# Expert-weight splitter: deeper raw and cut rings, and a second pass that starts from the pieces still resident in SBUF

A Trainium2 kernel in raw Bass, reviewed for correctness before it was run.

## The reference

~~~python
import numpy as np
import jax
import jax.numpy as jnp
def _softmax(x, axis=-1):
    return jax.nn.softmax(x, axis=axis)
def _gelu(x):
    return jax.nn.gelu(x, approximate=True)
def _silu(x):
    return jax.nn.silu(x)
def _sigmoid(x):
    return jax.nn.sigmoid(x)
def _layernorm(x, axis=-1, eps=1e-05):
    m = jnp.mean(x, axis=axis, keepdims=True)
    v = jnp.var(x, axis=axis, keepdims=True)
    return (x - m) / jnp.sqrt(v + eps)
def _scatter_add(tgt, idx, src, axis=0):
    return tgt.at[idx].add(src)
def _segment_sum(src, seg, n):
    return jax.ops.segment_sum(src, seg, n)
kernel_name = 'mk_hybrid_d1_jaxref_r8_614759'
def setup_inputs(seed: int=0):
    np.random.seed(seed)
    _w = jnp.asarray
    def _L0_attn_a_setup():
        import jax, jax.numpy as jnp
        import numpy as np
        HEAD_NUM = 16
        key = jax.random.key(seed)
        ks = jax.random.split(key, 9)
        B, S, D = (4, 256, 128)
        def xavier(k, shape):
            limit = jnp.sqrt(6.0 / (shape[0] + shape[1]))
            return jax.random.uniform(k, shape, jnp.float32, -limit, limit)
        return {'x': jax.random.normal(ks[0], (B, S, D), jnp.float32), 'Wq': xavier(ks[1], (D, D)), 'bq': jnp.zeros((D,), jnp.float32), 'Wk': xavier(ks[2], (D, D)), 'bk': jnp.zeros((D,), jnp.float32), 'Wv': xavier(ks[3], (D, D)), 'bv': jnp.zeros((D,), jnp.float32), 'Wo': xavier(ks[4], (D, D)), 'bo': jnp.zeros((D,), jnp.float32)}
    _L0_attn_a_in = _L0_attn_a_setup()
    def _L0_attn_b_setup():
        import jax, jax.numpy as jnp
        import numpy as np
        B, S, DIM = (2, 256, 128)
        H, W = (16, 32)
        HD = DIM // H
        SCALE = HD ** (-0.5)
        key = jax.random.key(seed)
        ks = jax.random.split(key, 9)
        std = DIM ** (-0.5)
        return {'x': jax.random.normal(ks[0], (B, S, DIM), dtype=jnp.float32), 'Wq': jax.random.normal(ks[1], (DIM, DIM), dtype=jnp.float32) * std, 'bq': jnp.zeros((DIM,), dtype=jnp.float32), 'Wk': jax.random.normal(ks[2], (DIM, DIM), dtype=jnp.float32) * std, 'bk': jnp.zeros((DIM,), dtype=jnp.float32), 'Wv': jax.random.normal(ks[3], (DIM, DIM), dtype=jnp.float32) * std, 'bv': jnp.zeros((DIM,), dtype=jnp.float32), 'Wo': jax.random.normal(ks[4], (DIM, DIM), dtype=jnp.float32) * std, 'bo': jnp.zeros((DIM,), dtype=jnp.float32)}
    _L0_attn_b_in = _L0_attn_b_setup()
    def _L0_ffn_setup():
        import jax, jax.numpy as jnp
        import numpy as np
        from jax import lax
        HIDDEN = 128
        INTER = 64
        E = 64
        K = 6
        G = 8
        TG = 4
        NSH = 2
        ISH = INTER * NSH
        def _moe_forward(hidden_states, gate_w, gate_bias, eg_w, eu_w, ed_w, sg_w, su_w, sd_w):
            B, S, H = hidden_states.shape
            x = hidden_states.reshape(-1, H)
            T = x.shape[0]
            shared = jax.nn.silu(x @ sg_w.T) * (x @ su_w.T) @ sd_w.T
            logits = x @ gate_w.T
            scores = jax.nn.sigmoid(logits) + gate_bias
            group_scores = scores.reshape(T, G, E // G).max(axis=-1)
            _, sel_groups = lax.top_k(group_scores, TG)
            group_mask = jnp.zeros((T, G), scores.dtype).at[jnp.arange(T)[:, None], sel_groups].set(1.0)
            mask = jnp.repeat(group_mask, E // G, axis=1)
            masked_scores = scores * mask
            topk_w, topk_i = lax.top_k(masked_scores, K)
            topk_w = topk_w / (topk_w.sum(axis=-1, keepdims=True) + 1e-08)
            comb = jnp.zeros((T, E), x.dtype).at[jnp.arange(T)[:, None], topk_i].add(topk_w)
            h = jax.nn.silu(jnp.einsum('th,eih->eti', x, eg_w)) * jnp.einsum('th,eih->eti', x, eu_w)
            routed = jnp.einsum('eti,ehi,te->th', h, ed_w, comb)
            return (shared + routed).reshape(B, S, H)
        key = jax.random.key(seed)
        ks = jax.random.split(key, 9)
        s = 0.02
        return {'hidden_states': jax.random.normal(ks[0], (1, 128, HIDDEN), jnp.float32), 'gate_w': jax.random.normal(ks[1], (E, HIDDEN), jnp.float32) * s, 'gate_bias': jnp.zeros((E,), jnp.float32), 'eg_w': jax.random.normal(ks[2], (E, INTER, HIDDEN), jnp.float32) * s, 'eu_w': jax.random.normal(ks[3], (E, INTER, HIDDEN), jnp.float32) * s, 'ed_w': jax.random.normal(ks[4], (E, HIDDEN, INTER), jnp.float32) * s, 'sg_w': jax.random.normal(ks[5], (ISH, HIDDEN), jnp.float32) * s, 'su_w': jax.random.normal(ks[6], (ISH, HIDDEN), jnp.float32) * s, 'sd_w': jax.random.normal(ks[7], (HIDDEN, ISH), jnp.float32) * s}
    _L0_ffn_in = _L0_ffn_setup()
    _d = {'L0_attn_a_x': _L0_attn_a_in['x'], 'L0_attn_a_Wq': _L0_attn_a_in['Wq'], 'L0_attn_a_bq': _L0_attn_a_in['bq'], 'L0_attn_a_Wk': _L0_attn_a_in['Wk'], 'L0_attn_a_bk': _L0_attn_a_in['bk'], 'L0_attn_a_Wv': _L0_attn_a_in['Wv'], 'L0_attn_a_bv': _L0_attn_a_in['bv'], 'L0_attn_a_Wo': _L0_attn_a_in['Wo'], 'L0_attn_a_bo': _L0_attn_a_in['bo'], 'L0_attn_b_Wq': _L0_attn_b_in['Wq'], 'L0_attn_b_bq': _L0_attn_b_in['bq'], 'L0_attn_b_Wk': _L0_attn_b_in['Wk'], 'L0_attn_b_bk': _L0_attn_b_in['bk'], 'L0_attn_b_Wv': _L0_attn_b_in['Wv'], 'L0_attn_b_bv': _L0_attn_b_in['bv'], 'L0_attn_b_Wo': _L0_attn_b_in['Wo'], 'L0_attn_b_bo': _L0_attn_b_in['bo'], 'L0_ffn_gate_w': _L0_ffn_in['gate_w'], 'L0_ffn_gate_bias': _L0_ffn_in['gate_bias'], 'L0_ffn_eg_w': _L0_ffn_in['eg_w'], 'L0_ffn_eu_w': _L0_ffn_in['eu_w'], 'L0_ffn_ed_w': _L0_ffn_in['ed_w'], 'L0_ffn_sg_w': _L0_ffn_in['sg_w'], 'L0_ffn_su_w': _L0_ffn_in['su_w'], 'L0_ffn_sd_w': _L0_ffn_in['sd_w']}
    _x0 = _d['L0_attn_a_x']
    _d['L0_attn_a_x'] = jax.random.normal(jax.random.fold_in(jax.random.key(seed), 1), (2, 1024, 128), dtype=_x0.dtype)
    del _x0
    return _d
def reference(L0_attn_a_x, L0_attn_a_Wq, L0_attn_a_bq, L0_attn_a_Wk, L0_attn_a_bk, L0_attn_a_Wv, L0_attn_a_bv, L0_attn_a_Wo, L0_attn_a_bo, L0_attn_b_Wq, L0_attn_b_bq, L0_attn_b_Wk, L0_attn_b_bk, L0_attn_b_Wv, L0_attn_b_bv, L0_attn_b_Wo, L0_attn_b_bo, L0_ffn_gate_w, L0_ffn_gate_bias, L0_ffn_eg_w, L0_ffn_eu_w, L0_ffn_ed_w, L0_ffn_sg_w, L0_ffn_su_w, L0_ffn_sd_w):
    def _L0_attn_a_ref(x, Wq, bq, Wk, bk, Wv, bv, Wo, bo):
        import jax, jax.numpy as jnp
        import numpy as np
        HEAD_NUM = 16
        B, S, D = x.shape
        H = HEAD_NUM
        hd = D // H
        def proj(W, b):
            return (x @ W.T + b).reshape(B, S, H, hd).transpose(0, 2, 1, 3)
        Q, K, V = (proj(Wq, bq), proj(Wk, bk), proj(Wv, bv))
        scale = 1.0 / jnp.sqrt(jnp.float32(hd))
        scores = jnp.einsum('bhqd,bhkd->bhqk', Q, K) * scale
        attn = jax.nn.softmax(scores, axis=-1)
        out = jnp.einsum('bhqk,bhkd->bhqd', attn, V)
        out = out.transpose(0, 2, 1, 3).reshape(B, S, D)
        return out @ Wo.T + bo
    def _L0_attn_b_ref(x, Wq, bq, Wk, bk, Wv, bv, Wo, bo):
        import jax, jax.numpy as jnp
        import numpy as np
        B, S, DIM = (2, 256, 128)
        H, W = (16, 32)
        HD = DIM // H
        SCALE = HD ** (-0.5)
        b, s, dim = x.shape
        q = (x @ Wq + bq).reshape(b, s, H, HD).transpose(0, 2, 1, 3)
        k = (x @ Wk + bk).reshape(b, s, H, HD).transpose(0, 2, 1, 3)
        v = (x @ Wv + bv).reshape(b, s, H, HD).transpose(0, 2, 1, 3)
        scores = jnp.einsum('bhid,bhjd->bhij', q, k) * SCALE
        i = jnp.arange(s)[:, None]
        j = jnp.arange(s)[None, :]
        valid = (j <= i) & (j >= i - W + 1)
        scores = jnp.where(valid, scores, -jnp.inf)
        attn = jax.nn.softmax(scores, axis=-1)
        out = jnp.einsum('bhij,bhjd->bhid', attn, v)
        out = out.transpose(0, 2, 1, 3).reshape(b, s, dim)
        return out @ Wo + bo
    def _L0_ffn_ref(hidden_states, gate_w, gate_bias, eg_w, eu_w, ed_w, sg_w, su_w, sd_w):
        import jax, jax.numpy as jnp
        import numpy as np
        from jax import lax
        HIDDEN = 128
        INTER = 64
        E = 64
        K = 6
        G = 8
        TG = 4
        NSH = 2
        ISH = INTER * NSH
        def _moe_forward(hidden_states, gate_w, gate_bias, eg_w, eu_w, ed_w, sg_w, su_w, sd_w):
            B, S, H = hidden_states.shape
            x = hidden_states.reshape(-1, H)
            T = x.shape[0]
            shared = jax.nn.silu(x @ sg_w.T) * (x @ su_w.T) @ sd_w.T
            logits = x @ gate_w.T
            scores = jax.nn.sigmoid(logits) + gate_bias
            group_scores = scores.reshape(T, G, E // G).max(axis=-1)
            _, sel_groups = lax.top_k(group_scores, TG)
            group_mask = jnp.zeros((T, G), scores.dtype).at[jnp.arange(T)[:, None], sel_groups].set(1.0)
            mask = jnp.repeat(group_mask, E // G, axis=1)
            masked_scores = scores * mask
            topk_w, topk_i = lax.top_k(masked_scores, K)
            topk_w = topk_w / (topk_w.sum(axis=-1, keepdims=True) + 1e-08)
            comb = jnp.zeros((T, E), x.dtype).at[jnp.arange(T)[:, None], topk_i].add(topk_w)
            h = jax.nn.silu(jnp.einsum('th,eih->eti', x, eg_w)) * jnp.einsum('th,eih->eti', x, eu_w)
            routed = jnp.einsum('eti,ehi,te->th', h, ed_w, comb)
            return (shared + routed).reshape(B, S, H)
        return _moe_forward(hidden_states, gate_w, gate_bias, eg_w, eu_w, ed_w, sg_w, su_w, sd_w)
    x = L0_attn_a_x
    x = x + _L0_attn_a_ref(_layernorm(x, axis=-1), L0_attn_a_Wq, L0_attn_a_bq, L0_attn_a_Wk, L0_attn_a_bk, L0_attn_a_Wv, L0_attn_a_bv, L0_attn_a_Wo, L0_attn_a_bo)
    x = x + _L0_ffn_ref(_layernorm(x, axis=-1), L0_ffn_gate_w, L0_ffn_gate_bias, L0_ffn_eg_w, L0_ffn_eu_w, L0_ffn_ed_w, L0_ffn_sg_w, L0_ffn_su_w, L0_ffn_sd_w)
    x = x + _L0_attn_b_ref(_layernorm(x, axis=-1), L0_attn_b_Wq, L0_attn_b_bq, L0_attn_b_Wk, L0_attn_b_bk, L0_attn_b_Wv, L0_attn_b_bv, L0_attn_b_Wo, L0_attn_b_bo)
    x = x + _L0_ffn_ref(_layernorm(x, axis=-1), L0_ffn_gate_w, L0_ffn_gate_bias, L0_ffn_eg_w, L0_ffn_eu_w, L0_ffn_ed_w, L0_ffn_sg_w, L0_ffn_su_w, L0_ffn_sd_w)
    return x
_drawn_inputs = setup_inputs
def setup_inputs(seed=0):
    import zlib
    import numpy as np
    out = dict(_drawn_inputs(seed))
    spreads = {'L0_attn_a_bq': (0.0, 0.658),
     'L0_attn_a_bk': (0.0, 0.8),
     'L0_attn_a_bv': (0.0, 0.1),
     'L0_attn_a_bo': (0.0, 0.1),
     'L0_attn_b_bq': (0.0, 0.338),
     'L0_attn_b_bk': (0.0, 0.8),
     'L0_attn_b_bv': (0.0, 0.1),
     'L0_attn_b_bo': (0.0, 0.1),
     'L0_ffn_gate_bias': (0.0, 0.8)}
    factors = {'L0_ffn_gate_w': 8.0,
     'L0_ffn_eg_w': 8.0,
     'L0_ffn_eu_w': 8.0,
     'L0_ffn_ed_w': 8.0,
     'L0_ffn_sg_w': 5.27,
     'L0_ffn_su_w': 5.257,
     'L0_ffn_sd_w': 5.229}
    for name, (base, spread) in spreads.items():
        noise = np.random.default_rng([zlib.crc32(name.encode()), seed]).standard_normal(out[name].shape)
        drawn = base * np.exp(spread * noise) if base else spread * noise
        out[name] = jnp.asarray(drawn.astype(out[name].dtype))
    for name, factor in factors.items():
        out[name] = (out[name] * factor).astype(out[name].dtype)
    return out
~~~

## The kernel before

This version passed the check below.

Parts that the change does not touch are left out, as marked.

~~~python
from contextlib import ExitStack
import concourse.bass as bass
from concourse import mybir
F32 = mybir.dt.float32
BF16 = mybir.dt.bfloat16
F16 = mybir.dt.float16
I32 = mybir.dt.int32
U32 = mybir.dt.uint32
ACT = mybir.ActivationFunctionType
ALU = mybir.AluOpType
AX = mybir.AxisListType
P = 128
B, S, C = 2, 1024, 128
NT = B * S // P
TB = S // P
H, HD = 16, 8
HG = 4
G = H // HG
NG = B * G
CH = 512
NC = B * S // CH
SLOTS = 6
RUNS = ((0, 3, 0, 0), (3, 2, 0, 1), (5, 1, 0, 2))
STORES = 16 * 2 * G
LOADS = 16 * 2 * len(RUNS)
SR = SLOTS * HD
MAXROW = 64
VW = 32
WIN = 32
BAND = P + WIN
BARRED = -1e30
EPS = 1e-5
SCALE = float(HD) ** -0.5
class Env:
    pass
def semaphore(nc, env, name):
    env.semaphores.append(nc.alloc_semaphore(name))
# ... lines 38 to 42 left out
def layer_norm(nc, ctx, env, tag):
    sb = lambda n, s: ctx.enter_context(nc.sbuf_tensor(f"{tag}_{n}", s, F32))
# ... lines 45 to 49 left out
    w.tp = [ctx.enter_context(nc.psum_tensor(f"{tag}_tp{i}", [P, CH], F32)) for i in range(2)]
    w.step, w.var_ready, w.sd_ready, w.xn_ready, w.turned, w.copied = (semaphore(nc, env, f"{tag}_{n}") for n in (
        "step", "var_ready", "sd_ready", "xn_ready", "turned", "copied"))
    return w
def norm_vector(dve, env, w):
# ... lines 55 to 59 left out
    dve.wait_ge(w.step, 2 * NT)
    dve.tensor_scalar(w.ve[:, :], w.mv[:, :, 1], EPS, None, ALU.add).then_inc(w.var_ready, 1)
    dve.wait_ge(w.sd_ready, 1)
    dve.reciprocal(w.r0[:, :], w.sd[:, :]).then_inc(w.step, 1)
    dve.wait_ge(w.step, 2 * NT + 1)
    dve.tensor_tensor(w.r1[:, :], w.r0[:, :], w.r0[:, :], ALU.mult).then_inc(w.step, 1)
    dve.wait_ge(w.step, 2 * NT + 2)
    dve.scalar_tensor_tensor(w.r1[:, :], w.r1[:, :], -0.5, w.ve[:, :], ALU.mult, ALU.mult).then_inc(w.step, 1)
    dve.wait_ge(w.step, 2 * NT + 3)
    dve.scalar_tensor_tensor(w.rstd[:, :], w.r1[:, :], 1.5, w.r0[:, :], ALU.add, ALU.mult).then_inc(w.step, 1)
    dve.wait_ge(w.step, 2 * NT + 4)
    for t in range(NT):
        dve.tensor_scalar(w.xn[:, t, :], env.x[:, t, :], w.mv[:, t, 0:1], w.rstd[:, t:t + 1],
                          ALU.subtract, ALU.mult).then_inc(w.xn_ready, 1)
def norm_tensor(pe, env, w):
    for t in range(NT):
# ... lines 76 to 86 left out
def project_qkv(nc, env, tag, first):
    with ExitStack() as ctx:
        sb = lambda n, s, d: ctx.enter_context(nc.sbuf_tensor(f"{tag}_{n}", s, d))
        sem = lambda n: semaphore(nc, env, f"{tag}_{n}")
# ... lines 91 to 93 left out
        HIGH, MID, LOW = (0, 2), (1, 1), (2, 0)
        pq = [ctx.enter_context(nc.psum_tensor(f"{tag}_pq{i}", [P, CH], F32)) for i in range(4)]
        pv = [ctx.enter_context(nc.psum_tensor(f"{tag}_pv{i}", [P, CH], F32)) for i in range(2)]
# ... lines 97 to 101 left out
        ORDER = [(w, c) for b in range(B) for w in range(2) for c in range(b * NC // B, (b + 1) * NC // B)]
        @block.tensor
        def _(pe):
# ... lines 105 to 111 left out
            for n, (w, c) in enumerate(ORDER):
                if n == len(ORDER) // 2:
                    values(0, NT // 2)
                pe.wait_ge(norm.copied, c + 1)
# ... lines 116 to 121 left out
        def _(act):
            norm_scalar(act, env, norm)
            def middle(n):
                w, c = ORDER[n]
                act.wait_ge(rest_ready, n + 1)
                act.copy(part[:, w, MID[w], c * CH:(c + 1) * CH], rest[:, n % 4, :]).then_inc(mid_ready, 1)
            for n, (w, c) in enumerate(ORDER):
                act.wait_ge(mm_done, n + 1)
                if n >= 4:
# ... lines 131 to 135 left out
                if n:
                    middle(n - 1)
            middle(len(ORDER) - 1)
        @block.vector
        def _(dve):
            norm_vector(dve, env, norm)
            def low(n):
                w, c = ORDER[n]
                cs = slice(c * CH, (c + 1) * CH)
                dve.wait_ge(mid_ready, n + 1)
                dve.tensor_tensor(part[:, w, LOW[w], cs], rest[:, n % 4, :], part[:, w, MID[w], cs], ALU.subtract).then_inc(low_ready, 1)
            for n, (w, c) in enumerate(ORDER):
                cs = slice(c * CH, (c + 1) * CH)
                dve.wait_ge(high_ready, n + 1)
                dve.tensor_tensor(rest[:, n % 4, :], full[:, n % 4, :], part[:, w, HIGH[w], cs], ALU.subtract).then_inc(rest_ready, 1)
                if n:
                    low(n - 1)
            low(len(ORDER) - 1)
            for c in range(NC):
                dve.wait_ge(v_done, 4 * (c + 1))
# ... lines 156 to 161 left out
        def _(sp):
            for b in range(B):
                for w in range(2):
                    sp.wait_ge(low_ready, (2 * b + w + 1) * NC // B)
                    for g in range(G):
                        sp.dma_start(env.stack[w, b * G + g].rearrange("s r t -> r s t"),
                                     part[32 * g:32 * g + 32, w, :, b * S:(b + 1) * S]).then_inc(env.stored[b], 16)
                if b == 0:
                    sp.wait_ge(env.stored[0], STORES)
                    sp.wait_ge(env.q_cleared, 3)
                    if first:
                        sp.wait_ge(constants_set, len(ZERO_ROWS) - 4)
                    load_group(sp, env, 0, 0)
        @block.gpsimd
        def _(pool):
            for k in range(3):
                pool.memset(env.qs[k][MAXROW:MAXROW + 3, :, :].bitcast(U32), 0).then_inc(env.q_cleared, 1)
            if first:
# ... lines 180 to 186 left out
                for k in range(3):
                    pool.memset(env.vg[k][:, :, :, :], 1.0).then_inc(constants_set, 1)
                pool.wait_ge(constants_set, 6 + len(ZERO_ROWS) - 4)
def load_group(sp, env, n, k):
    for slot, slots, *part in RUNS:
# ... lines 192 to 194 left out
def attend_full(nc, env, tag):
    STEPS = 2 * TB
    FREE = 2
    FREE_SC = 3
    ONE = 1
    AHEAD = 4
    NS = 4 * STEPS
    with ExitStack() as ctx:
        sb = lambda n, s, d: ctx.enter_context(nc.sbuf_tensor(f"{tag}_{n}", s, d))
        ps = lambda n, s, d: ctx.enter_context(nc.psum_tensor(f"{tag}_{n}", s, d))
        sem = lambda n: semaphore(nc, env, f"{tag}_{n}")
# ... lines 206 to 221 left out
        LOOPED = 6
        def stages(eng, stage):
            with eng.Fori(0, LOOPED // 3) as i:
                for k in range(3):
                    stage(i, k, True, True)
# ... lines 227 to 230 left out
        TURN_TILE = 4 * 1
        def turn_bank(k):
            return sc_bank((k + 1) % 3, TURN_TILE)[:, :].bitcast(BF16)[0:3 * HG * TB, 0:P]
        def score_blocks(s, k, nxt, nxt2):
            if s < STEPS - AHEAD:
                return [(1, (k + 1) % 3, s + AHEAD)] if nxt else []
            return [(2, (k + 2) % 3, s - (STEPS - AHEAD))] if nxt2 else []
        @block.sync
        def _(sp):
# ... lines 240 to 245 left out
            load_group(sp, env, 1, 1)
            sp.wait_ge(env.stored[1], STORES)
            for q in range(RAW_RING):
                split_load(sp, weights, q)
            max_rows(0, 0)
            def stage(r, k, nxt, nxt2):
# ... lines 252 to 282 left out
        def _(pe):
# ... lines 284 to 316 left out
            for n in range(2):
                pe.wait_ge(loaded[n], LOADS)
                for blk in range(STEPS if n == 0 else AHEAD):
                    if n == 1 and 4 * blk == TURN_TILE:
                        turn_max(0, 0, True)
# ... lines 322 to 350 left out
        def _(act):
# ... lines 352 to 357 left out
            def exponential(n, s, pr):
                e = 2 * s + pr
                act.wait_ge(st_done, ONE + n * 2 * STEPS + e + 1)
                act.activation(prob[e % 4][:, :, :].rearrange("p a c -> p (a c)"),
                               st[pr][:, :, :].rearrange("p a c -> p (a c)"), ACT.Exp,
                               scale=SCALE).then_inc(exp_done, 1)
            def sums_out(n, half):
                act.wait_ge(pv_done, ONE + n * STEPS + TB * (half + 1))
# ... lines 366 to 388 left out
        def _(dve):
# ... lines 390 to 394 left out
            def cut_max(n, k):
# ... lines 396 to 401 left out
                dve.wait_ge(m_step, 5 * n + 2)
                dve.tensor_tensor(m2[:, :], m1[:, :], mparts[:, 0, :], ALU.subtract).then_inc(m_step, 1)
                dve.wait_ge(m_step, 5 * n + 3)
                dve.tensor_copy(mparts[:, 1, :], m2[:, :]).then_inc(m_step, 1)
                dve.wait_ge(m_step, 5 * n + 4)
                dve.tensor_tensor(mparts[:, 2, :], m2[:, :], mparts[:, 1, :], ALU.subtract).then_inc(m_step, 1)
            for blk in range(STEPS):
                reduce_block(0, 0, blk)
# ... lines 410 to 421 left out
def attend_banded(nc, env, tag):
    STEPS = TB
    FREE_ST, FREE_SC = 3, 2
    ONE = 1
    AHEAD = 4
    TURN = 0
    W2 = 2 * BAND
    with ExitStack() as ctx:
        sb = lambda n, s, d: ctx.enter_context(nc.sbuf_tensor(f"{tag}_{n}", s, d))
        ps = lambda n, s, d: ctx.enter_context(nc.psum_tensor(f"{tag}_{n}", s, d))
        sem = lambda n: semaphore(nc, env, f"{tag}_{n}")
# ... lines 433 to 448 left out
        LOOPED = 6
        def stages(eng, stage):
            with eng.Fori(0, LOOPED // 3) as i:
                for k in range(3):
                    stage(i, k, True, True)
            stage(LOOPED // 3, 0, True, False)
            stage(LOOPED // 3, 1, False, False)
        def score_blocks(s, k, nxt, nxt2):
            if s < STEPS - AHEAD:
                return [(1, (k + 1) % 3, s + AHEAD)] if nxt else []
            return [(2, (k + 2) % 3, s - (STEPS - AHEAD))] if nxt2 else []
        @block.sync
        def _(sp):
# ... lines 462 to 468 left out
            max_rows(0, 0)
            sp.wait_ge(env.stored[1], STORES)
            def stage(r, k, nxt, nxt2):
                n = r * 3 + k
# ... lines 473 to 500 left out
        def _(pe):
            def scores(n, k, qt):
                mask = mask_q if qt else mask_q0
                for pr in range(2):
                    pe.wait_ge(red_done, n * 2 * STEPS + 2 * qt + pr + 1)
                    pe.matmul(sc[pr][:, :], env.ident16[:, :], mask[:, :], start=True, stop=True)
                    for h in range(2):
                        j = 2 * pr + h
                        first = 0 if qt else WIN
                        mm = pe.matmul(sc[pr][:, h * BAND + first:(h + 1) * BAND], qs[k][:, j, qt * P:(qt + 1) * P],
                                       ks[k][:, j, qt * P - WIN + first:(qt + 1) * P], start=False, stop=True,
# ... lines 512 to 532 left out
            for n in range(2):
                pe.wait_ge(loaded[n], LOADS)
                for qt in range(STEPS if n == 0 else AHEAD):
                    scores(n, n, qt)
                if n == 0:
                    turn_max(0)
            def stage(r, k, nxt, nxt2):
# ... lines 540 to 542 left out
                for s in range(STEPS):
                    width = BAND if s < STEPS - 1 else P
                    if s == STEPS - AHEAD and nxt2:
                        pe.wait_ge(loaded[(k + 2) % 3], (r + (k + 2) // 3) * LOADS + LOADS)
# ... lines 547 to 567 left out
        def _(act):
# ... lines 569 to 576 left out
            def stage(r, k, nxt, nxt2):
                n = r * 3 + k
                for s in range(STEPS):
                    if s >= 2:
                        act.wait_ge(pv_done, ONE + n * STEPS + s - 1)
                    for pr in range(2):
                        e = 2 * s + pr
                        act.wait_ge(st_done, ONE + n * 2 * STEPS + e + 1)
                        act.activation(prob[e % 4][:, :], st[(k + e) % 3][:, :], ACT.Exp,
                                       scale=SCALE).then_inc(exp_done, 1)
                    if s in (TB // 2, STEPS - 1):
                        half = 0 if s == TB // 2 else 1
                        act.wait_ge(pv_done, ONE + n * STEPS + TB // 2 * (half + 1))
                        act.copy(env.u[:, bass.ds(n, 1), half * CH:(half + 1) * CH].rearrange("p o c -> p (o c)"),
# ... lines 591 to 595 left out
        def _(dve):
# ... lines 597 to 602 left out
            def cut_max(n, k):
# ... lines 604 to 608 left out
                dve.wait_ge(m_step, 4 * n + 1)
                dve.tensor_tensor(m2[:, :], m, mparts[:, 0, :], ALU.subtract).then_inc(m_step, 1)
                dve.wait_ge(m_step, 4 * n + 2)
                dve.tensor_copy(mparts[:, 1, :], m2[:, :]).then_inc(m_step, 1)
                dve.wait_ge(m_step, 4 * n + 3)
                dve.tensor_tensor(mparts[:, 2, :], m2[:, :], mparts[:, 1, :], ALU.subtract).then_inc(m_step, 1)
            for qt in range(STEPS):
                reduce_tile(0, 0, qt)
# ... lines 617 to 627 left out
def project_out(nc, env, tag):
    with ExitStack() as ctx:
        sb = lambda n, s, d: ctx.enter_context(nc.sbuf_tensor(f"{tag}_{n}", s, d))
        ps = lambda n, s, d: ctx.enter_context(nc.psum_tensor(f"{tag}_{n}", s, d))
        sem = lambda n: semaphore(nc, env, f"{tag}_{n}")
# ... lines 633 to 678 left out
        def _(dve):
# ... lines 680 to 683 left out
            def divide(t):
# ... lines 685 to 690 left out
                dve.tensor_tensor(att[:, t % 2, :].rearrange("p (h i) -> p h i", h=H), heads[:, :, 0:HD],
                                  rden[:, t, :].rearrange("p (h i) -> p h i", i=1).to_broadcast([P, H, HD]),
                                  ALU.mult).then_inc(att_ready, 1)
            def add(t):
                dve.wait_ge(out_done, t + 1)
# ... lines 696 to 702 left out
ZERO_ROWS = [(k, 64, P) for k in range(3)] + [(k, 32, MAXROW) for k in range(6)]
def set_up(nc, env, d):
    with ExitStack() as ctx:
        sem = lambda n: semaphore(nc, env, f"setup_{n}")
# ... lines 707 to 734 left out
        def _(pool):
            for m in (env.ident[:, :], env.ident16[:, :], *(m[:, :] for m in env.masks)):
                pool.memset(m, 0.0).then_inc(made, 1)
            pool.wait_ge(made, 2 + len(env.masks))
            for m in (env.ident, env.ident16):
                pool.affine_select(out=m[:, :], in_=m[:, :], compare_op=ALU.not_equal, fill=1.0, base=0,
                                   pattern=[[-1, P]], channel_multiplier=1).then_inc(made, 1)
            pool.wait_ge(made, 7)
            def keep(m, base, step, multiplier):
                v = m[:, :].rearrange("p (a r) -> p a r", a=2)
                pool.affine_select(out=v, in_=v, compare_op=ALU.is_ge, fill=BARRED, base=base,
                                   pattern=[[0, 2], [step, BAND]], channel_multiplier=multiplier).then_inc(made, 1)
            mq, mq0, mk = env.masks
            for m in (mq, mq0):
                keep(m, -1, 1, -1)
            keep(mk, 0, 1, -1)
            pool.wait_ge(made, 10)
            for m in (mq, mq0):
                keep(m, WIN, -1, 1)
            keep(mk, WIN - 1, -1, 1)
            pool.wait_ge(made, 13)
            keep(mq0, -WIN, 1, 0)
            pool.wait_ge(made, 14)
            for m in (env.fresh, env.fresh_groups):
                pool.memset(m[:, :, :], 1.0).then_inc(made, 1)
            pool.wait_ge(made, 16)
            for m in (env.fresh, env.fresh_groups):
                pool.memset(m[:, :, 0:1], 0.0).then_inc(made, 1)
            pool.wait_ge(made, 18)
def attention(nc, env, a, tag, attend, first=False):
    env.wqk, env.bqk, env.wv, env.bv, env.wo, env.bo = a.wqk, a.bqk, a.wv, a.bv, a.wo, a.bo
    with ExitStack() as ctx:
        sb = lambda n, s, d: ctx.enter_context(nc.sbuf_tensor(f"{tag}_{n}", s, d))
        env.u = sb("u", [P, NG, S], F32)
        env.loaded = [semaphore(nc, env, f"{tag}_loaded{i}") for i in range(3)]
        env.stored = [semaphore(nc, env, f"{tag}_stored{b}") for b in range(B)]
        env.q_cleared = semaphore(nc, env, f"{tag}_q_cleared")
        env.vn = sb("vn", [P, NG, TB, HG * HD], F32)
        with ExitStack() as c2:
            env.xnT = c2.enter_context(nc.sbuf_tensor(f"{tag}_xnT", [P, B * S], F32))
            project_qkv(nc, env, tag + "qkv", first)
        attend(nc, env, tag + "att")
        project_out(nc, env, tag + "out")
    end_of_layer(nc, env)
E, INTER, GROUPS, TOPG, TOPK = 64, 64, 8, 4, 6
SHARED = 2
PAIRS = (E + SHARED) // 2
ROWS = SHARED + E
ALL = PAIRS * P
EXP_BITS = 0x7F800000
HALF_TOP = 2.0 ** 14
PIECE = 11
PIECES = [(i, j) for i in range(3) for j in range(0, PAIRS, PIECE)]
RAW_RING, CUT_RING = 4, 3
POOL_PIECES = (1, 4, 7)
def splitter(nc, ctx, env, d):
    sb = lambda n, s, t: ctx.enter_context(nc.sbuf_tensor(f"split_{n}", s, t))
    sem = lambda n: semaphore(nc, env, f"split_{n}")
    w = Env()
    w.raw = [sb(f"raw{i}", [P, PIECE, P], F32) for i in range(RAW_RING)]
    w.cut = [sb(f"cut{i}", [P, PIECE, 2, P], F16) for i in range(CUT_RING)]
    w.top = sb("top", [P, len(PIECES)], F32)
    w.alltop = sb("alltop", [P, len(PIECES)], F32)
    w.pow2 = sb("pow2", [P, 3], F32)
    w.scale = sb("scale", [P, 3], F32)
    w.raw_in = [sem(f"raw_in{i}") for i in range(RAW_RING)]
    w.stored = [sem(f"stored{i}") for i in range(CUT_RING)]
    w.topped, w.reduced, w.step, w.high, w.pool_high, w.low = map(sem, (
        "topped", "reduced", "step", "high", "pool_high", "low"))
    w.sources = [d[n].rearrange("p (j c) -> p j c", c=P) for n in ("wg", "wu", "wd")]
    return w
def split_load(sp, w, q):
    i, j = PIECES[q % len(PIECES)]
    sp.dma_start(w.raw[q % RAW_RING][:, :, :], w.sources[i][:, j:j + PIECE, :]).then_inc(w.raw_in[q % RAW_RING], 16)
def split_sync(sp, env, w):
    N = len(PIECES)
    def store(p):
        i, j = PIECES[p]
        sp.wait_ge(w.low, p + 1)
        sp.dma_start(env.wsplit[j:j + PIECE, :, 2 * i * P:2 * (i + 1) * P].rearrange("j p n -> p j n"),
                     w.cut[p % CUT_RING][:, :, :, :].rearrange("p j a c -> p j (a c)")).then_inc(w.stored[p % CUT_RING], 16)
    for q in range(RAW_RING, 2 * N):
        before = q - RAW_RING
        if before < N:
            sp.wait_ge(w.topped, before + 1)
        else:
            sp.wait_ge(w.low, before - N + 1)
        split_load(sp, w, q)
        if q - N >= RAW_RING - 1:
            store(q - N - (RAW_RING - 1))
    for p in range(N - RAW_RING + 1, N):
        store(p)
    for i in range(CUT_RING):
        sp.wait_ge(w.stored[i], 16 * (N // CUT_RING))
def split_gpsimd(pool, w):
    N = len(PIECES)
    pool.wait_ge(w.topped, N)
    pool.partition_all_reduce(w.alltop[:, :], w.top[:, :], P, bass.bass_isa.ReduceOp.max).then_inc(w.reduced, 1)
    pool.wait_ge(w.step, 4)
    for n, p in enumerate(POOL_PIECES):
        i, q = PIECES[p][0], N + p
        pool.wait_ge(w.raw_in[q % RAW_RING], 16 * (q // RAW_RING + 1))
        if p >= CUT_RING:
            pool.wait_ge(w.stored[p % CUT_RING], 16 * (p // CUT_RING))
        pool.tensor_scalar(w.cut[p % CUT_RING][:, :, 0, :], w.raw[q % RAW_RING][:, :, :], w.scale[:, i:i + 1], None,
                           ALU.mult).then_inc(w.pool_high, 1)
def split_vector(dve, env, w):
    N = len(PIECES)
    for q in range(N):
        dve.wait_ge(w.raw_in[q % RAW_RING], 16 * (q // RAW_RING + 1))
        dve.tensor_reduce(w.top[:, q:q + 1], w.raw[q % RAW_RING][:, :, :].rearrange("p j c -> p (j c)"), AX.X, ALU.max,
                          apply_absolute_value=True).then_inc(w.topped, 1)
    dve.wait_ge(w.reduced, 1)
    dve.tensor_reduce(w.pow2[:, :], w.alltop[:, :].rearrange("p (i j) -> p i j", i=3), AX.X, ALU.max).then_inc(w.step, 1)
    dve.wait_ge(w.step, 1)
    dve.tensor_scalar(w.pow2[:, :].bitcast(I32), w.pow2[:, :].bitcast(I32), EXP_BITS, None,
                      ALU.bitwise_and).then_inc(w.step, 1)
    dve.wait_ge(w.step, 2)
    dve.tensor_scalar(w.pow2[:, :], w.pow2[:, :], 2.0 ** -60, 1.0 / HALF_TOP, ALU.max, ALU.mult).then_inc(w.step, 1)
    dve.wait_ge(w.step, 3)
    dve.reciprocal(w.scale[:, :], w.pow2[:, :]).then_inc(w.step, 1)
    dve.tensor_copy(env.unscale[:, 0:3], w.pow2[:, :]).then_inc(w.step, 1)
    dve.wait_ge(w.step, 5)
    dve.tensor_tensor(env.unscale[:, 3:4], w.scale[:, 0:1], w.scale[:, 1:2], ALU.mult).then_inc(w.step, 1)
    dve.wait_ge(w.step, 6)
    dve.tensor_scalar(env.unscale[:, 3:4], env.unscale[:, 3:4], 2.0 ** -29, None, ALU.mult).then_inc(w.step, 1)
    dve.tensor_scalar(env.unscale[:, 4:5], env.unscale[:, 0:1], env.unscale[:, 1:2], 2.0 ** 29,
                      ALU.mult, ALU.mult).then_inc(w.step, 1)
    dve.wait_ge(w.step, 8)
    dve.tensor_tensor(env.unscale[:, 4:5], env.unscale[:, 4:5], env.unscale[:, 2:3], ALU.mult).then_inc(w.step, 1)
    done = 0
    for p, (i, j) in enumerate(PIECES):
        q = N + p
        if p in POOL_PIECES:
            dve.wait_ge(w.pool_high, POOL_PIECES.index(p) + 1)
        else:
            dve.wait_ge(w.raw_in[q % RAW_RING], 16 * (q // RAW_RING + 1))
            if p >= CUT_RING:
                dve.wait_ge(w.stored[p % CUT_RING], 16 * (p // CUT_RING))
            dve.tensor_scalar(w.cut[p % CUT_RING][:, :, 0, :], w.raw[q % RAW_RING][:, :, :], w.scale[:, i:i + 1], None,
                              ALU.mult).then_inc(w.high, 1)
            done += 1
            dve.wait_ge(w.high, done)
        dve.scalar_tensor_tensor(w.cut[p % CUT_RING][:, :, 1, :], w.raw[q % RAW_RING][:, :, :], w.scale[:, i:i + 1],
                                 w.cut[p % CUT_RING][:, :, 0, :], ALU.mult, ALU.subtract).then_inc(w.low, 1)
    dve.wait_ge(w.step, 9)
def route(nc, env, tag):
    with ExitStack() as ctx:
        sb = lambda n, s, t: ctx.enter_context(nc.sbuf_tensor(f"{tag}_{n}", s, t))
        ps = lambda n, s, t: ctx.enter_context(nc.psum_tensor(f"{tag}_{n}", s, t))
        sem = lambda n: semaphore(nc, env, f"{tag}_{n}")
        sc, masked, weighted = (sb(n, [P, NT, E], F32) for n in ("sc", "masked", "weighted"))
        gs = sb("gs", [P, NT, GROUPS], F32)
        gsel = sb("gsel", [P, NT, GROUPS], F32)
        total = sb("total", [P, NT], F32)
        inv = sb("inv", [P, NT], F32)
        lg = [ps(f"lg{i}", [P, NT // 2, E], F32) for i in range(2)]
        lg_done, sig_ready, step, masked_ready, inv_ready, weighted_ready = map(sem, (
            "lg_done", "sig_ready", "step", "masked_ready", "inv_ready", "weighted_ready"))
        xh_ready, xl_ready = map(sem, ("xh_ready", "xl_ready"))
        def picker(name, n):
            w = Env()
            w.top8 = sb(name + "_top8", [P, NT, 8], F32)
            w.above = sb(name + "_above", [P, NT, 8], F32)
            w.quota = sb(name + "_quota", [P, NT], F32)
            w.gt, w.eq, w.rank, w.keep = (sb(f"{name}_{m}", [P, NT, n], BF16) for m in ("gt", "eq", "rank", "keep"))
            return w
        of_groups, of_experts = picker("groups", GROUPS), picker("experts", E)
        norm = layer_norm(nc, ctx, env, tag + "ln")
        block = ctx.enter_context(nc.Block())
        @block.tensor
        def _(pe):
            norm_tensor(pe, env, norm)
            for t in range(NT):
                if t % 4 == 0:
                    pe.wait_ge(norm.copied, t // 4 + 1)
                mm = pe.matmul(lg[t // 8][:, t % 8, :], env.xnT[:, t * P:(t + 1) * P], env.gate[:, :],
                               start=True, stop=True)
                if t % 8 == 7:
                    mm.then_inc(lg_done, 1)
        @block.scalar
        def _(act):
            norm_scalar(act, env, norm)
            for i in range(2):
                act.wait_ge(lg_done, i + 1)
                act.activation(sc[:, 8 * i:8 * i + 8, :], lg[i][:, :, :], ACT.Sigmoid).then_inc(sig_ready, 1)
            for c in range(NC):
                cs = slice(c * CH, (c + 1) * CH)
                act.copy(env.xh[:, cs], env.xnT[:, cs]).then_inc(xh_ready, 1)
        @block.gpsimd
        def _(pool):
            for c in range(NC):
                cs = slice(c * CH, (c + 1) * CH)
                pool.wait_ge(xh_ready, c + 1)
                pool.tensor_tensor(env.xl[:, cs], env.xnT[:, cs], env.xh[:, cs], ALU.subtract).then_inc(xl_ready, 1)
            pool.wait_ge(xl_ready, NC)
            pool.wait_ge(inv_ready, 1)
            pool.tensor_tensor(weighted[:, :, :], masked[:, :, :],
                               inv[:, :].rearrange("p (t o) -> p t o", o=1).to_broadcast([P, NT, E]),
                               ALU.mult).then_inc(weighted_ready, 1)
        @block.sync
        def _(sp):
# ... lines 937 to 939 left out
        def _(dve):
            count = [0]
            def goes_on(ins):
                ins.then_inc(step, 1)
                count[0] += 1
            def done(ins):
                goes_on(ins)
                dve.wait_ge(step, count[0])
# ... lines 948 to 951 left out
            def pick(w, values, n, k, fresh):
# ... lines 953 to 955 left out
                goes_on(dve.tensor_tensor(w.gt[:, :, :], values[:, :, :], wide(kth, n), ALU.is_gt))
                done(dve.tensor_tensor(w.eq[:, :, :], values[:, :, :], wide(kth, n), ALU.is_equal))
                goes_on(dve.tensor_reduce(w.quota[:, :], w.above[:, :, 0:k], AX.X, ALU.add))
                flat = lambda a: a[:, :, :].rearrange("p t e -> p (t e)")
                done(dve.tensor_tensor_scan(flat(w.rank), flat(fresh), flat(w.eq), 0.0, ALU.mult, ALU.add))
                done(dve.tensor_scalar(w.quota[:, :], w.quota[:, :], -1.0, float(k), ALU.mult, ALU.add))
                done(dve.tensor_tensor(w.keep[:, :, :], w.rank[:, :, :], wide(w.quota[:, :], n), ALU.is_le))
                done(dve.tensor_tensor(w.keep[:, :, :], w.keep[:, :, :], w.eq[:, :, :], ALU.mult))
                done(dve.tensor_tensor(w.keep[:, :, :], w.keep[:, :, :], w.gt[:, :, :], ALU.add))
            norm_vector(dve, env, norm)
            dve.wait_ge(sig_ready, 2)
            done(dve.tensor_tensor(sc[:, :, :], sc[:, :, :], env.gate_bias[:, :].rearrange(
                "p (o e) -> p o e", o=1).to_broadcast([P, NT, E]), ALU.add))
            done(dve.tensor_reduce(gs[:, :, :], sc[:, :, :].rearrange("p t (g e) -> p t g e", g=GROUPS), AX.X, ALU.max))
            best(of_groups, gs)
            pick(of_groups, gs, GROUPS, TOPG, env.fresh_groups)
            square = lambda a: a[:, :, :].rearrange("p t (g o) -> p t g o", g=GROUPS)
            done(dve.tensor_copy(gsel[:, :, :], of_groups.keep[:, :, :]))
            dve.tensor_tensor(square(masked), square(sc), gsel[:, :, :].rearrange(
                "p t (g o) -> p t g o", o=1).to_broadcast([P, NT, GROUPS, GROUPS]), ALU.mult).then_inc(masked_ready, 1)
            dve.wait_ge(masked_ready, 1)
            best(of_experts, masked)
            done(dve.tensor_reduce(total[:, :], of_experts.top8[:, :, 0:TOPK], AX.X, ALU.add))
            done(dve.tensor_scalar(total[:, :], total[:, :], 1e-8, None, ALU.add))
            done(dve.reciprocal(inv[:, :], total[:, :]))
            dve.tensor_scalar(inv[:, :], inv[:, :], env.unscale[:, 3:4], None, ALU.mult).then_inc(inv_ready, 1)
            pick(of_experts, masked, E, TOPK, env.fresh)
            goes_on(dve.tensor_copy(env.comb[:, :, 0:SHARED], env.unscale[:, 3:4].rearrange("p (o e) -> p o e", o=1)
                                    .to_broadcast([P, NT, 2])))
            dve.wait_ge(weighted_ready, 1)
            done(dve.tensor_tensor(env.comb[:, :, SHARED:ROWS], of_experts.keep[:, :, :], weighted[:, :, :], ALU.mult))
def load_matrices(sp, env, j, k):
    sp.dma_start(env.wt[k][:, :, :].rearrange("p a c -> p (a c)"), env.wsplit[j, :, :]).then_inc(env.wt_in[k], 16)
def experts(nc, env, tag):
    QN = PAIRS * NC
    FREE_UP, FREE3 = 2, 3
    ONE = 1
    BODY = 3 * NC
    ROUNDS = PAIRS // 3
    with ExitStack() as ctx:
        sb = lambda n, s, t: ctx.enter_context(nc.sbuf_tensor(f"{tag}_{n}", s, t))
        ps = lambda n, s, t: ctx.enter_context(nc.psum_tensor(f"{tag}_{n}", s, t))
        sem = lambda n: semaphore(nc, env, f"{tag}_{n}")
# ... lines 999 to 1003 left out
        hid = [sb(f"hid{i}", [P, CH], F32) for i in range(3)]
        high = [sb(f"high{i}", [P, CH], F16) for i in range(3)]
        low = [sb(f"low{i}", [P, CH], F16) for i in range(3)]
        sums = [sb(f"sums{i}", [P, CH], F32) for i in range(NC)]
        gate = [ps(f"gate{i}", [P, CH], F32) for i in range(2)]
# ... lines 1009 to 1015 left out
        block = ctx.enter_context(nc.Block())
        def looped(eng, body):
            with eng.Fori(0, ROUNDS - 1) as r:
                for i in range(BODY):
                    body(r * BODY + i, i, r, False)
# ... lines 1021 to 1042 left out
        def _(pe):
            def gate_up(q, i, r):
# ... lines 1045 to 1048 left out
                pe.wait_ge(up_ready, q + 1)
                for bank, a, done in ((gate, 0, g_done), (up, 2, u_done)):
                    o = bank[i % 2][:, :]
                    pe.matmul(o, wt[k][:, a, :], env.xh[:, cs], start=True, stop=False)
                    pe.matmul(o, wt[k][:, a, :], env.xl[:, cs], start=False, stop=False)
                    pe.matmul(o, wt[k][:, a + 1, :], env.xh[:, cs], start=False, stop=True).then_inc(done, 1)
            def down(q, i, first, last):
                c, k = i % NC, i // NC % 3
                o = acc[c][:, :]
                skip = dict(skip_group_check=True)
                pe.wait_ge(high_ready, q + 1)
                pe.matmul(o, wt[k][:, 4, :], high[i % 3][:, :], start=first, stop=False, **skip)
                pe.matmul(o, wt[k][:, 5, :], high[i % 3][:, :], start=False, stop=False, **skip)
                pe.wait_ge(low_ready, FREE3 + q + 1)
                pe.matmul(o, wt[k][:, 4, :], low[i % 3][:, :], start=False, stop=last, **skip).then_inc(down_done, 1)
            pe.sem_inc(down_done, FREE3)
            gate_up(0, 0, 0)
# ... lines 1066 to 1093 left out
        def _(act):
            def silu(q, i):
                act.wait_ge(g_done, q + 1)
                act.activation(sil[i % 2][:, :], gate[i % 2][:, :], ACT.Silu, scale=env.unscale[:, 0:1]).then_inc(sil_ready, 1)
            def high_part(q, i):
                act.wait_ge(down_done, q + 1)
                act.wait_ge(hid_ready, ONE + q + 1)
                act.copy(high[i % 3][:, :], hid[i % 3][:, :]).then_inc(high_ready, 1)
            silu(0, 0)
            silu(1, 1)
# ... lines 1104 to 1114 left out
            for c in range(NC):
                act.wait_ge(down_done, FREE3 + QN - NC + c + 1)
                act.activation(sums[c][:, :], acc[c][:, :], ACT.Identity,
                               scale=env.unscale[:, 4:5]).then_inc(sum_ready, 1)
        @block.vector
        def _(dve):
# ... lines 1121 to 1123 left out
            def times_up(q, i):
                dve.wait_ge(sil_ready, q + 1)
                dve.wait_ge(u_done, q + 1)
                dve.scalar_tensor_tensor(act_up[i % 3][:, :], up[i % 2][:, :], env.unscale[:, 1:2], sil[i % 2][:, :],
                                         ALU.mult, ALU.mult).then_inc(up_ready, 1)
            def times_weight(q, i, r):
                c, k = i % NC, i // NC % 3
# ... lines 1131 to 1134 left out
                dve.tensor_tensor(hid[i % 3][:, :], act_up[i % 3][:, :], cb[k][:, c * CH:(c + 1) * CH],
                                  ALU.mult).then_inc(hid_ready, 1)
            times_up(0, 0)
            times_up(1, 1)
# ... lines 1139 to 1152 left out
        def _(pool):
            pool.sem_inc(low_ready, FREE3)
            def body(q, i, r, last):
                pool.wait_ge(high_ready, q + 1)
                pool.wait_ge(down_done, q + 1)
                pool.tensor_tensor(low[i % 3][:, :], hid[i % 3][:, :], high[i % 3][:, :], ALU.subtract).then_inc(low_ready, 1)
            looped(pool, body)
def moe(nc, env, tag):
    with ExitStack() as ctx:
        env.xh = ctx.enter_context(nc.sbuf_tensor(f"{tag}_xh", [P, B * S], F16))
        env.xl = ctx.enter_context(nc.sbuf_tensor(f"{tag}_xl", [P, B * S], F16))
        env.comb = ctx.enter_context(nc.sbuf_tensor(f"{tag}_comb", [P, NT, ROWS], F32))
        env.wt = [ctx.enter_context(nc.sbuf_tensor(f"{tag}_wt{i}", [P, 6, P], F16)) for i in range(3)]
        env.wt_in = [semaphore(nc, env, f"{tag}_wt_in{i}") for i in range(3)]
        with ExitStack() as c2:
            env.xnT = c2.enter_context(nc.sbuf_tensor(f"{tag}_xnT", [P, B * S], F32))
# ... lines 1169 to 1171 left out
def transformer(nc, d, out):
    env = Env()
    with ExitStack() as ctx:
        sb = lambda n, s, t: ctx.enter_context(nc.sbuf_tensor(n, s, t))
# ... lines 1176 to 1194 left out
        env.sp_passed, env.pool_passed = (ctx.enter_context(nc.semaphore(n)) for n in ("sp_passed", "pool_passed"))
# ... lines 1196 to 1200 left out
        env.stack = nc.dram_tensor("stack", [2, NG, 3, HD * HG, S], BF16).ap()
        env.stackn = env.stack.rearrange("w n s (d j) t -> w n (s d) (j t)", d=HD)
        env.wsplit = nc.dram_tensor("wsplit", [PAIRS, P, 6 * P], F16).ap()
        env.comb_rows = nc.dram_tensor("comb", [ROWS, B * S], F32).ap()
# ... lines 1205 to 1210 left out
        out_done = ctx.enter_context(nc.semaphore("out_done"))
# ... lines 1212 to 1237 left out
def kernel(**inputs):
# ... lines 1239 to 1243 left out
    for name, a in lay_out(np, inputs).items():
        arrays[f"in_{name}_dram"] = a
        d[name] = nc.dram_tensor(f"in_{name}_dram", a.shape, mybir.dt.from_np(a.dtype), kind="ExternalInput").ap()
    out = nc.dram_tensor("out_0_dram", (B, S, C), F32, kind="ExternalOutput").ap()
# ... lines 1248 to 1251 left out
~~~

## The change

The splitter reads nine weight pieces once to find their largest magnitudes, then again to cut them into two fp16 halves stored to `wsplit`. The new version begins the second pass with the five pieces that the first pass left in the raw ring, so only four pieces are loaded again instead of nine. Both rings grow to five buffers, and the code that makes the high half becomes `cut_high`, shared by the Vector engine and GpSimd. The store order rotates to match, which should save DMA traffic and waiting.

~~~diff
--- before.py
+++ after.py
@@ -784,10 +784,12 @@
 EXP_BITS = 0x7F800000
 HALF_TOP = 2.0 ** 14
 PIECE = 11
 PIECES = [(i, j) for i in range(3) for j in range(0, PAIRS, PIECE)]
-RAW_RING, CUT_RING = 4, 3
-POOL_PIECES = (1, 4, 7)
+RAW_RING, CUT_RING = 5, 5
+RESIDENT = len(PIECES) - RAW_RING
+LOADED = 2 * len(PIECES) - RAW_RING
+POOL_CUTS = (2, 5, 8)
 def splitter(nc, ctx, env, d):
     sb = lambda n, s, t: ctx.enter_context(nc.sbuf_tensor(f"split_{n}", s, t))
     sem = lambda n: semaphore(nc, env, f"split_{n}")
     w = Env()
@@ -807,38 +809,35 @@
     i, j = PIECES[q % len(PIECES)]
     sp.dma_start(w.raw[q % RAW_RING][:, :, :], w.sources[i][:, j:j + PIECE, :]).then_inc(w.raw_in[q % RAW_RING], 16)
 def split_sync(sp, env, w):
     N = len(PIECES)
-    def store(p):
-        i, j = PIECES[p]
-        sp.wait_ge(w.low, p + 1)
+    for q in range(RAW_RING, N):
+        sp.wait_ge(w.topped, q - RAW_RING + 1)
+        split_load(sp, w, q)
+    for t in range(N):
+        sp.wait_ge(w.low, t + 1)
+        if N + t < LOADED:
+            split_load(sp, w, N + t)
+        i, j = PIECES[(RESIDENT + t) % N]
         sp.dma_start(env.wsplit[j:j + PIECE, :, 2 * i * P:2 * (i + 1) * P].rearrange("j p n -> p j n"),
-                     w.cut[p % CUT_RING][:, :, :, :].rearrange("p j a c -> p j (a c)")).then_inc(w.stored[p % CUT_RING], 16)
-    for q in range(RAW_RING, 2 * N):
-        before = q - RAW_RING
-        if before < N:
-            sp.wait_ge(w.topped, before + 1)
-        else:
-            sp.wait_ge(w.low, before - N + 1)
-        split_load(sp, w, q)
-        if q - N >= RAW_RING - 1:
-            store(q - N - (RAW_RING - 1))
-    for p in range(N - RAW_RING + 1, N):
-        store(p)
+                     w.cut[t % CUT_RING][:, :, :, :].rearrange("p j a c -> p j (a c)")).then_inc(w.stored[t % CUT_RING], 16)
     for i in range(CUT_RING):
-        sp.wait_ge(w.stored[i], 16 * (N // CUT_RING))
+        sp.wait_ge(w.stored[i], 16 * len(range(i, N, CUT_RING)))
+def cut_high(eng, w, t, done):
+    q = RESIDENT + t
+    i, j = PIECES[q % len(PIECES)]
+    eng.wait_ge(w.raw_in[q % RAW_RING], 16 * (q // RAW_RING + 1))
+    if t >= CUT_RING:
+        eng.wait_ge(w.stored[t % CUT_RING], 16 * (t // CUT_RING))
+    eng.tensor_scalar(w.cut[t % CUT_RING][:, :, 0, :], w.raw[q % RAW_RING][:, :, :], w.scale[:, i:i + 1], None,
+                      ALU.mult).then_inc(done, 1)
 def split_gpsimd(pool, w):
     N = len(PIECES)
     pool.wait_ge(w.topped, N)
     pool.partition_all_reduce(w.alltop[:, :], w.top[:, :], P, bass.bass_isa.ReduceOp.max).then_inc(w.reduced, 1)
     pool.wait_ge(w.step, 4)
-    for n, p in enumerate(POOL_PIECES):
-        i, q = PIECES[p][0], N + p
-        pool.wait_ge(w.raw_in[q % RAW_RING], 16 * (q // RAW_RING + 1))
-        if p >= CUT_RING:
-            pool.wait_ge(w.stored[p % CUT_RING], 16 * (p // CUT_RING))
-        pool.tensor_scalar(w.cut[p % CUT_RING][:, :, 0, :], w.raw[q % RAW_RING][:, :, :], w.scale[:, i:i + 1], None,
-                           ALU.mult).then_inc(w.pool_high, 1)
+    for t in POOL_CUTS:
+        cut_high(pool, w, t, w.pool_high)
 def split_vector(dve, env, w):
     N = len(PIECES)
     for q in range(N):
         dve.wait_ge(w.raw_in[q % RAW_RING], 16 * (q // RAW_RING + 1))
@@ -861,23 +860,20 @@
     dve.tensor_scalar(env.unscale[:, 4:5], env.unscale[:, 0:1], env.unscale[:, 1:2], 2.0 ** 29,
                       ALU.mult, ALU.mult).then_inc(w.step, 1)
     dve.wait_ge(w.step, 8)
     dve.tensor_tensor(env.unscale[:, 4:5], env.unscale[:, 4:5], env.unscale[:, 2:3], ALU.mult).then_inc(w.step, 1)
-    done = 0
-    for p, (i, j) in enumerate(PIECES):
-        q = N + p
-        if p in POOL_PIECES:
-            dve.wait_ge(w.pool_high, POOL_PIECES.index(p) + 1)
+    own = 0
+    for t in range(N):
+        if t in POOL_CUTS:
+            dve.wait_ge(w.pool_high, POOL_CUTS.index(t) + 1)
         else:
-            dve.wait_ge(w.raw_in[q % RAW_RING], 16 * (q // RAW_RING + 1))
-            if p >= CUT_RING:
-                dve.wait_ge(w.stored[p % CUT_RING], 16 * (p // CUT_RING))
-            dve.tensor_scalar(w.cut[p % CUT_RING][:, :, 0, :], w.raw[q % RAW_RING][:, :, :], w.scale[:, i:i + 1], None,
-                              ALU.mult).then_inc(w.high, 1)
-            done += 1
-            dve.wait_ge(w.high, done)
-        dve.scalar_tensor_tensor(w.cut[p % CUT_RING][:, :, 1, :], w.raw[q % RAW_RING][:, :, :], w.scale[:, i:i + 1],
-                                 w.cut[p % CUT_RING][:, :, 0, :], ALU.mult, ALU.subtract).then_inc(w.low, 1)
+            cut_high(dve, w, t, w.high)
+            own += 1
+            dve.wait_ge(w.high, own)
+        q = RESIDENT + t
+        i = PIECES[q % N][0]
+        dve.scalar_tensor_tensor(w.cut[t % CUT_RING][:, :, 1, :], w.raw[q % RAW_RING][:, :, :], w.scale[:, i:i + 1],
+                                 w.cut[t % CUT_RING][:, :, 0, :], ALU.mult, ALU.subtract).then_inc(w.low, 1)
     dve.wait_ge(w.step, 9)
 def route(nc, env, tag):
     with ExitStack() as ctx:
         sb = lambda n, s, t: ctx.enter_context(nc.sbuf_tensor(f"{tag}_{n}", s, t))
~~~

## The check

The check is the build for the chip, then a run in the instruction-level simulator with its race detector on. The run must end, and the outputs must be finite and agree with the reference within bounds. The ways it can end:

A. it passes
B. a data race: two accesses to the same memory (SBUF, PSUM or DRAM) that nothing orders, a PSUM bank conflict among them
C. a semaphore race: a wait that different increments can meet, or an increment or clear that is not ordered with a wait and can change what the wait sees
D. deadlock or hang: instructions wait on each other for ever, whether the build finds the cycle, the simulator stops, or the run times out
E. NaN or inf turns up in an output or on the way
F. wrong values: finite, but they differ from the reference by more than the check allows
G. a read of memory that was never written or still holds another tile's data, or an access out of bounds
H. the build refuses the kernel: no space, an operand or instruction that the hardware rules do not allow, or a check of the builder such as low-precision accumulation
I. the chip stops the program with an error

## The review, before the run

Constants: PAIRS = 33, PIECE = 11, so N = 9, RESIDENT = 4 and LOADED = 13. The second pass runs t = 0..8 on q = 4..12, with pieces 4,5,6,7,8,0,1,2,3.

**Residency.** The loop in `attend_full` over `range(RAW_RING)` loads q = 0..4. `split_sync` then loads q = 5..8 into slots 0..3 behind `sp.wait_ge(w.topped, q - RAW_RING + 1)`. After pass one, slot 4 holds q = 4 and slots 0..3 hold q = 5..8, exactly the first five q of pass two. `(RESIDENT + t) % N` at the store and `PIECES[q % N][0]` at the cut name the same piece, so data, scale and destination agree. All nine pieces are stored once, to disjoint regions of `wsplit`.

**Raw reloads.** `if N + t < LOADED` gives q = 9..12 at t = 0..3, into slots 4,0,1,2. Those slots were last read at t = 0,1,2,3, and SP waits `w.low` ≥ t+1 first. For t = 2 the GpSimd read is covered too: `pool_high` precedes the Vector instruction that raises `low`. SP no longer waits `topped` ≥ 5 before loading q = 9. The first-pass reduction is still ordered, because GpSimd waits `topped` ≥ 9 and Vector waits `reduced` before any cut.

**`raw_in` counts.** The wait is 16·(q//5+1). Slot 4 sees 16 for q = 4 and 32 for q = 9. Slots 0, 1 and 2 reach 48 for q = 10, 11 and 12. Slot 3 reaches 32 for q = 8. Each equals the number of loads into that slot. No slot has two loads in flight: each reload follows a wait for the previous load, through `topped` or `low`.

**Cut ring and `stored`.** For t = 5..8, `cut_high` waits `stored[t % 5]` ≥ 16, the store of t−5. GpSimd does this at t = 5 and 8, Vector at t = 6 and 7. Vector's low-half write at t = 5 and 8 inherits the order through `pool_high`. A slot's second store follows `low`, hence follows that wait, so increments do not mix. The closing `len(range(i, N, CUT_RING))` gives 2,2,2,2,1, matching the stores per slot. The old `N // CUT_RING` would have been wrong here and was replaced.

**Other counts.** POOL_CUTS gives three `pool_high` increments against waits 1, 2, 3. Vector makes six `high` increments and waits for each before reading the high half. There are nine `low` increments against nine SP waits.

**Deadlock.** Resident pieces need no new load, so t = 0..4 can run. At t ≥ 5 the cut needs the load and store issued by SP at iteration t−5, which need only `low` ≥ t−4. No cycle appears. GpSimd's cuts follow the same t order.

**Scale.** GpSimd still waits `step` ≥ 4, the reciprocal's increment. Vector has waited past it. Arithmetic and dtypes of the two cuts are unchanged.

**Early loads and overlay.** The raw loads follow `sp.wait_ge(env.stored[1], STORES)`, which protects the source buffer of the outstanding stack stores. The fifth load sits behind the same wait. Later buffers may move to other addresses, but the listing shows no new unordered overlap.

**Space.** This is the least certain place. A raw or cut buffer is 5632 bytes per partition; one more raw and two more cut buffers add 16,896 bytes. Visible large tiles are `u` 32 KiB, `vn` 8 KiB, `x` about 8 KiB, six q/k tiles about 48 KiB, the value tiles, and probability buffers of perhaps 16 KiB. With rings of 55 KiB the sum is roughly 190–195 KiB. The Trainium skill's page on SBUF gives about 208 KiB usable on trn2. It should fit, though some allocations are not shown. Three more semaphores are minor against the 256 on the core, of which some are reserved.

Chances: A 88%, B 3%, C 2%, D 1%, E 0.5%, F 1%, G 0.5%, H 3.5%, I 0.5%.

Forecast: A

## The result

The version passed the check.

## Why

With `PIECES` of nine, `RAW_RING` 5 gives `RESIDENT` = 4 and `LOADED` = 13.

**Residency.** Pass one puts q = 0..4 in slots 0..4 and q = 5..8 in slots 0..3. What stays is q = 4 in slot 4 and q = 5..8 in slots 0..3. Pass two opens on those with `q = RESIDENT + t`. The store uses `PIECES[(RESIDENT + t) % N]` and the scale uses `PIECES[q % N][0]`, so data, scale and DRAM address name one piece. Writing `PIECES[t]` at the store would have put correct numbers in wrong rows of `wsplit`: finite, wrong output (not run).

**Overwriting a resident piece.** Only q = 9..12 are loaded again, at t = 0..3, into slots 4, 0, 1, 2. Each slot is the one just consumed, and `sp.wait_ge(w.low, t + 1)` stands before `split_load(sp, w, N + t)`. The GpSimd read at t = 2 is covered because Vector waits `pool_high` before the instruction that raises `low`. Swapping the wait and the load would let the DMA write a slot still being read (not run).

**`raw_in` counts.** The wait is `16 * (q // RAW_RING + 1)`. Slot 4 is asked for 16 at q = 4 and 32 at q = 9. Slots 0, 1 and 2 are asked for 48 at q = 10, 11 and 12, their third loads. Slot 3 is asked for 32. Counting by t instead of q would ask slot 0 for only 32 at t = 6, a value its second load already supplied, so that wait would not show that the third load has landed (not run).

**Cut ring.** At t = 5..8 `cut_high` waits `w.stored[t % CUT_RING]` for 16, the store of t − 5. At t = 5 and 8 GpSimd makes that wait, and Vector's low-half write inherits it through `pool_high`. The second store of a slot follows `low`, hence follows that wait, so it cannot meet it early.

**End of the pass.** The stores per slot are 2, 2, 2, 2, 1, and `16 * len(range(i, N, CUT_RING))` asks for 32 four times and 16 once. The former `N // CUT_RING` was exact for three buffers; with five it would be 1, leaving the last four stores unawaited (not run).

**Same-engine order on Vector.** `dve.wait_ge(w.high, own)` stands between the write of the high half and the subtraction that reads it. `own` counts the six cuts Vector makes.

**No cycle.** t = 0..4 need no new load or free buffer. From t = 5, a cut needs the load and store that SP issues in its iteration t − 5, which wait only for `low` = t − 4.

**Space.** Three more buffers add 16,896 bytes per partition. The build accepted them.

The version before passed with the same scale computation and the same two cut formulas, and this version passed too. The runs do not isolate any one of these guards. They also do not show which addresses the larger rings share with other buffers, the margin of space left, or whether less reloading saved time.

## On a chip

The pass says nothing of speed: the Trainium skill's page "SBUF — State Buffer" says a GpSimd instruction and a Vector one in a two-port mode lock each other out of a shared port pair, so the gain from the GpSimd cuts is open. DMA completion timing also varies on a chip, but by the code each ring slot has its own semaphore and one load or store in flight, and every wait on those semaphores asks for full multiples of 16. No chip run is shown.

## The review in hindsight

The forecast was right. The deciding step was listing slot contents after pass one: "slot 4 holds q = 4 and slots 0..3 hold q = 5..8, exactly the first five q of pass two". That turned the skipped reloads into something countable, and the `raw_in` and `stored` numbers followed slot by slot.

It also closed the less obvious point that SP no longer waits for the fifth `topped` before loading q = 9, by following `topped`, `reduced` and then `low`. It saw that the closing wait had to change when nine stopped being a multiple of the ring size.

Two places rested on less. The overlay of the bigger rings was closed with "the listing shows no new unordered overlap", which is an absence, not an ordering line. The space figure was an estimate with allocations left out above. The review said the space was its least certain place, and the passing build settled that it fits.

## What to carry to other kernels

When a second pass over a ring starts from what the first pass left behind, write down the contents of every slot at the hand-over, then check that load, scale and store all use the same index. Derive each wait on a load semaphore from the number of loads made into that slot up to and including the one awaited, not from the trip of the new loop. When the ring size changes, look for totals that relied on even division, since a slot count of 2, 2, 2, 2, 1 needs its own closing wait. Give each in-flight slot its own DMA semaphore, as the Trainium skill's page "DMA: Bandwidth & Descriptors" advises.
